# A change to a kernel

A Trainium2 kernel in Tile for eight cores. Each change is traced through the code before it is run; then its result is given, and at the end why.

## The inputs

From the reference program:

~~~python
kernel_name = 'mk_adj_preln_d4_adj_r2_753952'
~~~

The reference program's inputs, by name, type and shape, before any split over the cores:

~~~text
x: bfloat16 [1354, 256]
adj: bfloat16 [1354, 1354]
L0_gnn_Wq: bfloat16 [256, 256]
L0_gnn_bq: bfloat16 [256]
L0_gnn_Wk: bfloat16 [256, 256]
L0_gnn_bk: bfloat16 [256]
L0_gnn_Wv: bfloat16 [256, 256]
L0_gnn_bv: bfloat16 [256]
L1_gnn_W_sa: bfloat16 [256, 256]
L1_gnn_a_sa: bfloat16 [1, 512]
L1_gnn_W_gcnb: bfloat16 [256, 256]
L1_gnn_b_gcnb: bfloat16 [256]
L1_gnn_Wa: bfloat16 [1, 512]
L1_gnn_ba: bfloat16 [1]
L1_gnn_Wb: bfloat16 [1, 512]
L1_gnn_bb: bfloat16 [1]
L2_gnn_W: bfloat16 [256, 256]
L2_gnn_b: bfloat16 [256]
L3_gnn_W: bfloat16 [256, 256]
L3_gnn_U: bfloat16 [256, 256]
~~~

## The kernel

This version passes the check below.

~~~python
import numpy as np
import ml_dtypes
import concourse.bass as bass
from concourse import mybir
BF = mybir.dt.bfloat16
F32 = mybir.dt.float32
AF = mybir.ActivationFunctionType
OP = mybir.AluOpType
AX = mybir.AxisListType
N, D, NC = 1354, 256, 8
Q = 170
NT = (96, 74)
WT = (96, 80)
NCH = (6, 5)
C0 = (0, 6)
C = 11
BIG = 1.0e30
VW = 258
BANKS = ((0, 3), (3, 3), (6, 3), (9, 2))
SBANKS = ((0, 3), (3, 3), (6, 2), (8, 2), (10, 1))
TBANKS = (((0, 5), (5, 5), (10, 1)), ((0, 6), (6, 5)))
ALL = [list(range(NC))]
def input_shard_spec():
    return {}
def _slot_tables():
    pad = np.zeros((128, C), np.float32)
    p = np.arange(128)
    r, a = p // 16, p % 16
    for c in range(5):
        l = 96 + 5 * a + c
        pad[(l >= Q) | (r * Q + l >= N), 6 + c] = -BIG
    own = np.zeros((240, C, Q), np.float32)
    for i in range(Q):
        a_i, c_i = (i // 6, i % 6) if i < 96 else ((i - 96) // 5, 6 + (i - 96) % 5)
        own[112 + a_i, c_i, i] = 1.0
    bf = ml_dtypes.bfloat16
    return pad.astype(bf), own.astype(bf)
def kernel(tc, ins, outs):
    with tc.manual_schedule():
        _body(tc, ins, outs)
def _body(tc, ins, outs):
    nc = tc.nc
    out = outs[0]
    pe, dve, act, pool, sp = nc.tensor, nc.vector, nc.scalar, nc.gpsimd, nc.sync
    pad_np, own_np = _slot_tables()
    pad_d = nc.inline_tensor(pad_np, name="padtab")
    own_d = nc.inline_tensor(own_np, name="owntab")
    pid = sp.partition_id()
    why = "partition_id is 0..7"
    def within(v, lo, hi):
        return nc.s_assert_within(v, lo, hi, skip_runtime_bounds_check_because=why)
    row0 = sp.snap(pid * Q)
    row1 = sp.snap(pid * Q + 96)
    row2 = within(sp.snap(pid * Q + 164 - (pid // 7) * 6), 164, 1348)
    with tc.sbuf_pool(name="sb", bufs=1) as sb, tc.psum_pool(name="ps", bufs=1) as ps:
        def S(shape, dt, name):
            return sb.tile(shape, dt, name=name)
        def bank(name, dt=F32):
            return ps.tile([128, 512 if dt == F32 else 1024], dt, name=name, tag="st", bufs=5)
        def small(name, dt=F32):
            return ps.tile([128, 512 if dt == F32 else 1024], dt, name=name, tag="sm", bufs=3)
        xt = S([96, 2, D], BF, "xt")
        sp.dma_start(out=xt[0:96, 0, :], in_=ins["x"][bass.ds(row0, 96), :])
        sp.dma_start(out=xt[0:68, 1, :], in_=ins["x"][bass.ds(row1, 68), :])
        sp.dma_start(out=xt[68:74, 1, :], in_=ins["x"][bass.ds(row2, 6), :])
        W = {}
        def wtile(nm):
            W[nm] = S([128, 2, D], BF, nm + "_s")
        def loadw(nm, eng):
            if nm not in W:
                wtile(nm)
            eng.dma_start(out=W[nm][:], in_=ins[nm][:, :].rearrange("(k p) f -> p k f", p=128))
        def loadr(nm, n, eng):
            W[nm] = S([1, n], BF, nm + "_s")
            src = ins[nm]
            src = src[:].unsqueeze(0) if len(src.shape) == 1 else src[:, :]
            eng.dma_start(out=W[nm][:], in_=src)
        loadw("L0_gnn_Wq", act)
        loadw("L0_gnn_Wk", act)
        bqc = S([128, 2], BF, "bqc")
        act.dma_start(out=bqc[:], in_=ins["L0_gnn_bq"][:].rearrange("(k p) -> p k", p=128))
        warm_src = S([128, 512], BF, "warm_src")
        dve.memset(warm_src[:], 0.0)
        warm_act = S([1, 2], F32, "warm_act")
        act.activation(warm_act[:, 0:1], warm_src[0:1, 0:1], AF.Exp)
        def warm(n, cols=512):
            w = small("warm")
            for _ in range(n):
                pe.matmul(w[:, 0:cols], warm_src[:, 0:128], warm_src[:, 0:cols], start=True, stop=True)
        loadw("L0_gnn_Wv", act)
        ident = S([128, 128], BF, "ident")
        onesb = S([128, 176], BF, "onesb")
        mhalf = S([128, 2], F32, "mhalf")
        pool.memset(onesb[:], 1.0)
        pool.affine_select(ident[:], onesb[:, 0:128], pattern=[[-1, 128]], compare_op=OP.is_equal,
                           fill=0.0, base=0, channel_multiplier=1)
        pool.memset(mhalf[:], -0.5)
        onesf = S([1, 1], F32, "onesf")
        pool.memset(onesf[:], 1.0)
        ident2 = S([128, 128], BF, "ident2")
        dve.tensor_scalar(ident2[:], ident[:], 2.0, None, OP.mult)
        adjn = S([96, 2, NC * Q], BF, "adjn")
        pool.memset(adjn[:, :, N:NC * Q], 0.0)
        adj = ins["adj"]
        sp.dma_start(out=adjn[0:96, 0, 0:N], in_=adj[bass.ds(row0, 96), :])
        sp.dma_start(out=adjn[0:68, 1, 0:N], in_=adj[bass.ds(row1, 68), :])
        sp.dma_start(out=adjn[68:74, 1, 0:N], in_=adj[bass.ds(row2, 6), :])
        padc = S([128, C], BF, "padc")
        sp.dma_start(out=padc[:], in_=pad_d[:, :])
        loadw("L1_gnn_W_sa", sp)
        loadw("L2_gnn_W", sp)
        bvb = S([96, D], BF, "bvb")
        sp.dma_start(out=bvb[:], in_=ins["L0_gnn_bv"][:].unsqueeze(0).to_broadcast([96, D]))
        wcol = S([128, 3, 4], BF, "wcol")
        loadr("L1_gnn_ba", 1, sp)
        loadr("L1_gnn_bb", 1, sp)
        hn = [S([96, 2, D], BF, f"hn{i}") for i in range(4)]
        yn = S([96, 2, D], BF, "yn")
        ht = {i: S([128, 2, 176], BF, f"ht{i}") for i in (0, 1, 3)}
        gh = [[S([128, NCH[t], VW if i in (0, 3) else D], BF, f"gh{i}{t}") for t in range(2)] for i in range(4)]
        vn = {i: S([96, 2, D], BF, f"vn{i}") for i in (0, 3)}
        gt0 = [S([128, 2, NC, WT[t]], BF, f"gta{t}") for t in range(2)]
        gt3 = [S([128, 2, NC, WT[t]], BF, f"gtd{t}") for t in range(2)]
        go = [S([NT[t], NC, D], BF, f"go{t}") for t in range(2)]
        vn1 = S([96, 2, VW], BF, "vn1")
        gv1 = [S([128, NCH[t], VW], BF, f"gv1{t}") for t in range(2)]
        srn = S([96, 2], F32, "srn")
        gsr = [S([128, NCH[t], 1], F32, f"gsr{t}") for t in range(2)]
        er = S([96, 2], F32, "er")
        rs2 = S([96, 2], F32, "rs2")
        gr2 = [S([128, NCH[t], 1], F32, f"gr2{t}") for t in range(2)]
        dr = S([96, 2], F32, "dr")
        adjb = [S([96, 2, NC, WT[t]], BF, f"adjb{t}") for t in range(2)]
        pool.memset(ht[0][:, :, Q:176], 0.0)
        for t in range(2):
            pool.memset(adjb[1][:, t, :, 74:80], 0.0)
        pool.memset(hn[0][64:96, 1, :], 0.0)
        pool.memset(vn[0][64:96, 1, :], 0.0)
        for t in range(2):
            pool.memset(gh[0][t][:, :, D:VW], 1.0)
        warm(6)
        shared = [g[:, :, 0:D] for gg in gh for g in gg] + [g[:] for g in gt0 + gt3 + go] + [g[:] for g in gv1 + gsr + gr2]
        with tc.collective(replica_groups=ALL, sems=16, shared_outs=shared) as cc:
            sem = list(cc.sems)
            nsem = [0]
            def send(dst, src, pattern, acquire, **sizes):
                s = sem[nsem[0]]
                nsem[0] += 1
                kw = {"sizes": sizes} if sizes else {}
                inc = cc.remote_dma_broadcast_einops(dst, src, remote_sem=s, repeat=pattern, **kw)
                return (s, inc, acquire)
            def send_all(calls):
                s = sem[nsem[0]]
                total, acquires = 0, []
                for f in calls:
                    i0 = nsem[0]
                    _, inc, acq = f()
                    nsem[0] = i0
                    total += inc
                    acquires += acq
                nsem[0] += 1
                return [(s, total, acquires)]
            def arrive(*tokens):
                for s, inc, acquire in tokens:
                    cc.wait_inc(s, inc, acquire=acquire)
            def send_rows(g, h, t):
                w = WT[t]
                return send(g[t][:, :, 0:D], h[0:w, t, :], "R (a c) f -> S (R a) c f", [g[t][:, :, 0:D]], a=16, c=NCH[t])
            def send_t(g, h, t):
                return send(g[t][:], h[:, :, t * 96:t * 96 + WT[t]], "R p k f -> S p k R f", [g[t][:]])
            def key_t(g, k, c):
                t = 0 if c < 6 else 1
                return g[t][:, k].rearrange("p r f -> p (r f)")[:, c - C0[t]::NCH[t]]
            def key_n(g, c):
                t = 0 if c < 6 else 1
                return g[t][:, c - C0[t]]
            ln = {}
            def layernorm(i, src, pre, post, mid=None):
                st, mv, ve, rs, xc = [], [], [], [], []
                ln[i] = (xc, rs)
                for t in range(2):
                    st.append(S([96, 6], F32, f"st{i}{t}"))
                    mv.append(S([96, 2], F32, f"mv{i}{t}"))
                    ve.append(S([96, 1], F32, f"ve{i}{t}"))
                    rs.append(S([96, 1], F32, f"rs{i}{t}"))
                    xc.append(S([96, D], F32, f"xc{i}{t}"))
                def stats(t):
                    dve.bn_stats(st[t][0:NT[t]], src[0:NT[t], t, :])
                def rstd(t):
                    n = NT[t]
                    dve.bn_aggr(mv[t][0:n], st[t][0:n])
                    dve.tensor_scalar(ve[t][0:n], mv[t][0:n, 1:2], 1e-5, None, OP.add)
                    pool.tensor_tensor(rs[t][0:n], ve[t][0:n], mhalf[0:n, 0:1], OP.pow)
                def center(t):
                    n = NT[t]
                    dve.tensor_scalar(xc[t][0:n], src[0:n, t, :], mv[t][0:n, 0:1], 0.0, OP.subtract, OP.max)
                pre(0)
                stats(0)
                rstd(0)
                center(0)
                pre(1)
                stats(1)
                act.mul(hn[i][0:96, 0, :], xc[0][:], rs[0][:])
                send0 = post(0)
                rstd(1)
                if send0:
                    send0()
                center(1)
                if mid:
                    mid()
                dve.tensor_scalar(hn[i][0:74, 1, :], xc[1][0:74], rs[1][0:74], None, OP.mult)
                send1 = post(1)
                if send1:
                    send1()
            def transpose_own(i, t, eng):
                n = NT[t]
                pt = small(f"pt{i}{t}", BF)
                v = pt[:, 0:192].rearrange("p (k f) -> p k f", k=2)
                for k in range(2):
                    pe.transpose(v[:, k, 0:n], hn[i][0:n, t, k * 128:k * 128 + 128], ident[0:n, 0:n])
                dst = ht[i][:, :, t * 96:t * 96 + n]
                if eng is act:
                    act.copy(dst, v[:, :, 0:n])
                else:
                    dve.tensor_copy(dst, v[:, :, 0:n])
            def col_of(row_ap, n, p, off):
                for j in range(n):
                    pe.matmul(p[:, off + j:off + j + 1], row_ap[:, j * 128:(j + 1) * 128], onesb[0:1, 0:1],
                              start=True, stop=True, skip_group_check=True)
            def transpose_w(w, dst, tag, late=False):
                p = small(tag, BF)
                v = p[:, 0:512].rearrange("p (k f) -> p k f", k=2)
                for dk in range(2):
                    for ek in range(2):
                        pe.transpose(v[:, dk, ek * 128:ek * 128 + 128], w[:, ek, dk * 128:dk * 128 + 128], ident[:])
                if late:
                    return lambda: act.copy(dst[:], v)
                act.copy(dst[:], v)
            def matw(lw, rw, dst, scale, tag):
                p = bank(tag)
                v = p[:].rearrange("p (k f) -> p k f", k=2)
                for dk in range(2):
                    for ek in range(2):
                        pe.matmul(v[:, dk, :], lw[:, ek, dk * 128:dk * 128 + 128], rw[:, ek, :],
                                  start=(dk == 0 and ek == 0), stop=(dk == 1 and ek == 1), skip_group_check=True)
                act.mul(dst[:], v, scale)
            def queries(m, hT, t, tag, eng, bias=None):
                n = NT[t]
                p = small(f"{tag}p{t}")
                v = p[:, 0:2 * n].rearrange("p (k f) -> p k f", k=2)
                g = S([128, 2, n], BF, f"{tag}{t}")
                for mk in range(2):
                    for k in range(2):
                        pe.matmul(v[:, mk, :], m[:, k, mk * 128:mk * 128 + 128], hT[:, k, t * 96:t * 96 + n],
                                  start=(mk == 0 and k == 0), stop=(k == 1), skip_group_check=True)
                if bias is None:
                    (act.copy if eng is act else dve.tensor_copy)(g[:], v)
                else:
                    for mk in range(2):
                        if eng is act:
                            act.activation(g[:, mk, :], v[:, mk, :], AF.Identity, bias=bias[:, mk:mk + 1])
                        else:
                            dve.tensor_scalar(g[:, mk, :], v[:, mk, :], bias[:, mk:mk + 1], None, OP.add)
                return g
            def values(i, w, t, p):
                n = NT[t]
                for k in range(2):
                    pe.matmul(p[0:n, t * D:t * D + D], ht[i][:, k, t * 96:t * 96 + n], w[:, k, :],
                              start=(t == 0 and k == 0), stop=(k == 1), skip_group_check=True)
            def values_out(i, t, p, eng):
                n = NT[t]
                (act.copy if eng is act else dve.tensor_copy)(vn[i][0:n, t, :], p[0:n, t * D:t * D + D])
            Wq, Wk = W["L0_gnn_Wq"], W["L0_gnn_Wk"]
            m0 = S([128, 2, D], BF, "m0")
            matw(Wq, Wk, m0, 1.0 / 16.0, "m0p")
            wvT = S([128, 2, D], BF, "wvT")
            c0 = S([128, 2], F32, "c0")
            e_t0, e_h1, e_h2, e_t3 = [], [], [], []
            adjt = S([128, C, Q], BF, "adjt")
            def adj_blocks(t):
                n = NT[t]
                v = adjn[0:n, t, :].rearrange("p (r f) -> p r f", r=NC)
                dve.tensor_copy(adjb[0][0:n, t], v[:, :, 0:96])
                dve.tensor_copy(adjb[1][0:n, t, :, 0:74], v[:, :, 96:Q])
            adjp = [bank(f"adjp{b}", BF) for b in range(4)]
            def adj_tr(b, t):
                c_, nch = BANKS[b]
                n = NT[t]
                for j in range(nch):
                    kt = 0 if c_ + j < 6 else 1
                    src = adjb[kt][0:n, t].rearrange("p r f -> p (r f)")[:, c_ + j - C0[kt]::NCH[kt]]
                    pe.transpose(adjp[b][:, j * Q + t * 96:j * Q + t * 96 + n], src, ident[0:n, 0:n])
            def adj_evac(b, eng):
                c_, nch = BANKS[b]
                d = adjt[:, c_:c_ + nch, :]
                s = adjp[b][:, 0:nch * Q].rearrange("p (c f) -> p c f", f=Q)
                (act.copy if eng is act else dve.tensor_copy)(d, s)
            c0p = small("c0p")
            def post0(t):
                transpose_own(0, t, act)
                if t == 0:
                    wv_out()
                    for m in range(2):
                        for k in range(2):
                            pe.matmul(c0p[:, m:m + 1], Wk[:, k, m * 128:m * 128 + 128], bqc[:, k:k + 1],
                                      start=(m == 0 and k == 0), stop=(m == 1 and k == 1), skip_group_check=True)
                    warm(1)
                else:
                    adj_tr(2, 0)
                    adj_tr(3, 0)
                return lambda: e_t0.append(send_t(gt0, ht[0], t))
            def mid0():
                adj_blocks(0)
                adj_tr(0, 0)
                adj_tr(1, 0)
                warm(1, 256)
            wv_out = transpose_w(W["L0_gnn_Wv"], wvT, "wvp", True)
            warm(2)
            layernorm(0, xt, lambda t: None, post0, mid0)
            adj_blocks(1)
            act.mul(c0[:], c0p[:, 0:2], 1.0 / 16.0)
            adj_tr(0, 1)
            adj_tr(1, 1)
            adj_evac(0, dve)
            adj_evac(1, act)
            g0 = [queries(m0, ht[0], 0, "g0", dve, c0)]
            adj_tr(2, 1)
            adj_tr(3, 1)
            adj_evac(2, dve)
            adj_evac(3, act)
            g0.append(queries(m0, ht[0], 1, "g0", act, c0))
            vp0 = small("vp0")
            for t in range(2):
                values(0, wvT, t, vp0)
            for t in range(2):
                values_out(0, t, vp0, act)
            e_h0 = send_all([lambda t=t: send_rows(gh[0], vn[0], t) for t in range(2)])
            late = ("L1_gnn_W_gcnb", "L3_gnn_W", "L3_gnn_U")
            for nm in late:
                wtile(nm)
                pool.memset(W[nm][:, 0, 0:1], 0.0)
            adjc = S([128, 11, 176], BF, "adjc")
            pool.memset(adjc[:, :, 0:6], 0.0)
            pool.memset(adjc[:, :, 170:176], 1.0)
            pool.memset(adjc[:, 10, :], 0.0)
            ownt = S([128, C, Q], BF, "ownt")
            pool.memset(ownt[:, 0, 0:1], 0.0)
            pool.memset(wcol[:, :, 0:1], 0.0)
            for j, nm in enumerate(("L1_gnn_a_sa", "L1_gnn_Wa", "L1_gnn_Wb")):
                sp.dma_start(out=wcol[:, j, :], in_=ins[nm][:, :].rearrange("o (j p) -> p (o j)", p=128))
            for nm in late:
                loadw(nm, sp)
            loadr("L1_gnn_b_gcnb", D, sp)
            loadr("L2_gnn_b", D, sp)
            sp.dma_start(out=ownt[:], in_=own_d[bass.ds(within(sp.snap(112 - pid * 16), 0, 112), 128), :, :])
            o7 = sp.snap((pid // 7) * 6)
            dst0 = within(sp.snap(6 - o7), 0, 6)
            colv = adj[:, bass.ds(within(sp.snap(row0 - o7), 0, 1184), Q)]
            sp.dma_start(out=adjc[:, 0:10, bass.ds(dst0, Q)],
                         in_=colv[0:1280, :].rearrange("(c p) i -> p c i", p=128))
            sp.dma_start(out=adjc[0:74, 10, bass.ds(dst0, Q)], in_=colv[1280:1354, :])
            for h in (hn[1], hn[2], vn[3]):
                pool.memset(h[64:96, 1, :], 0.0)
            pool.memset(yn[64:96, 1, :], 0.0)
            pool.memset(ht[3][:, :, Q:176], 0.0)
            pool.memset(vn1[64:96, 1, :], 0.0)
            pool.memset(vn1[:, :, D + 1:VW], 0.0)
            pool.memset(srn[:], 0.0)
            pool.memset(rs2[:], 0.0)
            xb = S([96, 2, D], F32, "xb")
            for t in range(2):
                pool.tensor_tensor(xb[0:NT[t], t, :], bvb[0:NT[t], :], xt[0:NT[t], t, :], OP.add)
            def view(tile, t, nch):
                return tile[:, 0:nch * NT[t]].rearrange("p (c f) -> p c f", f=NT[t])
            def open_bank(tag, t, b, lhs, rhs, pads=False):
                c_, nch = TBANKS[t][b]
                n = NT[t]
                st = bank(f"{tag}{t}{b}")
                v = view(st, t, nch)
                pads = pads and c_ + nch > 6
                if pads:
                    pe.matmul(v, ident[:], padc[:, c_:c_ + nch].unsqueeze(2).to_broadcast([128, nch, n]),
                              start=True, stop=False, skip_group_check=True)
                pe.matmul(v, lhs[:], rhs[:, c_:c_ + nch, t * 96:t * 96 + n], start=not pads, stop=False, skip_group_check=True)
                return v
            def softmax(i, s, g, gt):
                pm = [S([128, 2, NT[t]], BF, f"pm{i}{t}") for t in range(2)]
                nm = [S([NT[t], 1], BF, f"nm{i}{t}") for t in range(2)]
                et = [S([128, C, NT[t]], BF, f"et{i}{t}") for t in range(2)]
                def dots(t, b, j0=0, j1=9):
                    c_, nch = TBANKS[t][b]
                    for j in range(j0, min(j1, nch)):
                        for k in range(2):
                            pe.matmul(s[t][b][:, j, :], key_t(gt, k, c_ + j), g[t][:, k, :],
                                      start=False, stop=(j == nch - 1 and k == 1), skip_group_check=True)
                def top(t, b):
                    dve.tensor_reduce(pm[t][:, b, :], s[t][b].rearrange("p c f -> p f c"), AX.X, OP.max)
                def fold():
                    dve.tensor_tensor(pm[0][:, 0, :], s[0][2][:, 0, :], pm[0][:, 0, :], OP.max)
                def flip(t, between=None):
                    p = small(f"mt{i}{t}", BF)
                    for b in range(2):
                        if b and between:
                            between()
                        pe.transpose(p[0:NT[t], b * 128:b * 128 + 128], pm[t][:, b, :], ident[:])
                    return p
                def neg(t, p):
                    dve.tensor_reduce(nm[t][:], p[0:NT[t], 0:256], AX.X, OP.max, negate=True)
                def sub(t, order=range(3)):
                    n = NT[t]
                    for b in order[:len(TBANKS[t])]:
                        nch = TBANKS[t][b][1]
                        pe.matmul(s[t][b], nm[t][:].to_broadcast([n, 128]),
                                  ident[0:n, 0:n].unsqueeze(1).to_broadcast([n, nch, n]),
                                  start=False, stop=True, skip_group_check=True)
                def exp(t, steps=None):
                    for b, j, nch in steps or [(b, 0, nch) for b, (_, nch) in enumerate(TBANKS[t])]:
                        c_ = TBANKS[t][b][0] + j
                        act.activation(et[t][:, c_:c_ + nch, :], s[t][b][:, j:j + nch, :], AF.Exp)
                return et, dots, top, fold, flip, neg, sub, exp
            def rowsum(tag, et, t):
                p = small(tag)
                for c in range(C):
                    pe.matmul(p[0:NT[t], 0:1], et[:, c, :], onesb[:, 0:1], start=(c == 0), stop=(c == C - 1), skip_group_check=True)
                return p
            def gather(p, g, w, chunks, n, q0=0):
                v = p[:, 0:2 * n].rearrange("p (k f) -> p k f", k=2)
                for c in chunks:
                    for k in range(2):
                        pe.matmul(v[:, k, :], key_n(g, c)[:, k * 128:k * 128 + 128], w[:, c, q0:q0 + n],
                                  start=(c == 0 and k == 0), stop=(c == C - 1), skip_group_check=True)
                return v
            def evac(v, n, name, eng):
                u = S([128, 2, n], BF, name)
                (act.copy if eng is act else dve.tensor_copy)(u[:], v)
                return u
            def attend(p, et, g, t, width, chunks=range(C), first=True, last=True):
                n = NT[t]
                for c in chunks:
                    pe.matmul(p[0:n, 0:width], et[t][:, c, :], key_n(g, c)[:, 0:width],
                              start=(c == chunks[0] and first), stop=(c == chunks[-1] and last), skip_group_check=True)
            def attend_t(tag, p, et, g, den, eng):
                n = NT[1]
                v = gather(small(f"{tag}p"), g, et[1], range(C), n)
                dp = rowsum(f"{tag}d", den[1], 1)
                u = evac(v, n, tag, eng)
                for k in range(2):
                    pe.matmul(p[0:n, k * 128:k * 128 + 128], u[:, k, :], ident[:], start=(k == 0), stop=(k == 1), skip_group_check=True)
                return dp[0:n, 0:1]
            def project(p, u, w, t, start=True):
                n = NT[t]
                for k in range(2):
                    pe.matmul(p[0:n, 0:D], u[:, k, :], w[:, k, :], start=(start and k == 0), stop=(k == 1), skip_group_check=True)
            def open0(t, b):
                s0[t][b] = open_bank("s0", t, b, ident2, adjt, True)
            s0 = [[None] * 3, [None] * 2]
            wsT = S([128, 2, D], BF, "wsT")
            whl = S([128, 2, 2], BF, "whl")
            wrb = S([96, D], F32, "wrb")
            at = S([128, C, Q], BF, "at")
            m1 = S([128, C, Q], BF, "m1")
            gb_r = S([1, 2], BF, "gb_r")
            wg = S([128, 4, 3], BF, "wg")
            x1 = S([96, 2, D], F32, "x1")
            rd0 = S([96, 2], F32, "rd0")
            open0(0, 0)
            et0, dots, top, fold, flip, neg, sub, exp = softmax(0, s0, g0, gt0)
            arrive(e_t0[0])
            dots(0, 0)
            top(0, 0)
            open0(0, 2)
            open0(0, 1)
            arrive(e_t0[1])
            dots(0, 2)
            fold()
            dots(0, 1)
            top(0, 1)
            open0(1, 0)
            open0(1, 1)
            dots(1, 0, 0, 3)
            f0 = flip(0)
            neg(0, f0)
            dots(1, 0, 3)
            top(1, 0)
            dots(1, 1)
            top(1, 1)
            sub(0, (2, 0, 1))
            exp(0, ((2, 0, 1), (0, 0, 2), (0, 2, 3), (1, 0, 5)))
            o0 = [bank("o00"), None]
            arrive(*e_h0)
            attend(o0[0], et0, gh[0], 0, D + 1, (10,), last=False)
            f1 = flip(1, lambda: attend(o0[0], et0, gh[0], 0, D + 1, (0,), first=False, last=False))
            neg(1, f1)
            ws_out = transpose_w(W["L1_gnn_W_sa"], wsT, "wsp", True)
            dve.tensor_scalar(at[:], adjt[:], 0.0, None, OP.not_equal)
            dve.tensor_scalar(m1[:], adjt[:], 0.0, BIG, OP.is_equal, OP.mult)
            attend(o0[0], et0, gh[0], 0, D + 1, range(1, 5), first=False, last=False)
            sub(1)
            exp(1)
            ws_out()
            attend(o0[0], et0, gh[0], 0, D + 1, range(5, 10), first=False)
            o0[1] = bank("o01")
            den0 = [o0[0][0:96, D:D + 1], None]
            u0v = gather(small("u01p"), gh[0], et0[1], range(C), 74)
            u0 = evac(u0v, 74, "u01", act)
            wp = small("wlrp")
            for k in range(2):
                pe.matmul(wp[0:96, 0:D], wcol[:, 0, 2 + k:3 + k].to_broadcast([128, 96]), wsT[:, k, :],
                          start=(k == 0), stop=(k == 1), skip_group_check=True)
            act.mul(wrb[:], wp[0:96, 0:D], -0.99)
            dp0 = rowsum("u01d", et0[1], 1)
            for m in range(2):
                for k in range(2):
                    pe.matmul(dp0[:, 8 + m:9 + m], wsT[:, k, m * 128:m * 128 + 128], wcol[:, 0, k:k + 1],
                              start=False, stop=(k == 1), skip_group_check=True)
            for k in range(2):
                pe.matmul(o0[1][0:74, k * 128:k * 128 + 128], u0[:, k, :], ident[:], start=(k == 0), stop=(k == 1), skip_group_check=True)
            den0[1] = dp0[0:74, 0:1]
            act.mul(whl[:, 0, :], dp0[:, 8:10], 0.99)
            act.copy(gb_r[:, 0:1], W["L1_gnn_ba"][:])
            act.copy(gb_r[:, 1:2], W["L1_gnn_bb"][:])
            act.copy(wg[:, :, 0:2], wcol[:, 1:3, :].rearrange("p w j -> p j w"))
            act.copy(wg[:, 2:4, 2], whl[:, 0, :])
            def pre1(t):
                n = NT[t]
                dve.reciprocal(rd0[0:n, t:t + 1], den0[t])
                if t == 1:
                    dot_r(0)
                dve.scalar_tensor_tensor(x1[0:n, t, :], o0[t][0:n, 0:D], rd0[0:n, t:t + 1], xb[0:n, t, :], OP.mult, OP.add)
            def key_score(t):
                n = NT[t]
                dve.tensor_tensor(srn[0:n, t:t + 1], dr[0:n, t:t + 1], ln[1][1][t][0:n], OP.mult)
            def scaled_values(t):
                n = NT[t]
                act.activation(er[0:96, t:t + 1], srn[0:96, t:t + 1], AF.Exp, scale=1.0 / 99.0)
                p = small(f"vp1{t}")
                for k in range(2):
                    pe.matmul(p[0:n, 0:D], ht[1][:, k, t * 96:t * 96 + n], W["L1_gnn_W_sa"][:, k, :], start=(k == 0), stop=(k == 1))
                act.mul(vn1[0:n, t, 0:D], p[0:n, 0:D], er[0:n, t:t + 1])
            def post1(t):
                if t == 0:
                    dve.scalar_tensor_tensor(whl[:, 1, :], dp0[:, 8:10], 0.99, whl[:, 0, :], OP.mult, OP.subtract)
                    act.copy(cnt[0:1, 0, 0:Q], cnt_p[0:1, 0:Q])
                    e_h1.append(send_rows(gh[1], hn[1], t))
                    transpose_own(1, t, act)
                    open_b()
                    slope(0)
            slb = bank("slb")
            def slope(t):
                n = NT[t]
                for hl in range(2):
                    for k in range(2):
                        pe.matmul(slb[:, t * 96:t * 96 + n], whl[:, hl, k:k + 1].to_broadcast([128, 128]), ht[1][:, k, t * 96:t * 96 + n],
                                  start=(hl == 0 and k == 0), stop=(hl == 1 and k == 1), skip_group_check=True)
            dot_s = S([96, D], F32, "dot_s")
            def dot_r(t):
                n = NT[t]
                dve.scalar_tensor_tensor(dot_s[0:n, :], ln[1][0][t][0:n], 1.0, wrb[0:n, :], OP.mult, OP.mult, accum_out=dr[0:n, t:t + 1])
            cnt_p = small("cntp")
            for c in range(C):
                pe.matmul(cnt_p[0:1, 0:Q], onesb[:, 0:1], at[:, c, :], start=(c == 0), stop=(c == C - 1), skip_group_check=True)
            cnt = S([1, 2, 176], F32, "cnt")
            pool.memset(cnt[:], 1.0)
            b2f = S([1, D], F32, "b2f")
            pool.tensor_copy(b2f[:], W["L2_gnn_b"][:])
            pbb = bank("pb")
            pb = [pbb[:, 0:D], pbb[:, D:2 * D]]
            def open_b():
                for t in range(2):
                    n = NT[t]
                    pe.matmul(pb[t][0:n, :], onesb[0:1, 0:n], W["L1_gnn_b_gcnb"][:, :], start=(t == 0), stop=False, skip_group_check=True)
            e_s = []
            ac = S([128, 11, 176], BF, "ac")
            def ac_part(a, b):
                dve.tensor_scalar(ac[:, a:b, :], adjc[:, a:b, :], 0.0, None, OP.not_equal)
            def mid1():
                key_score(0)
                scaled_values(0)
                dot_r(1)
                key_score(1)
                e_s.extend(send_all([lambda t=t: send(gsr[t][:], srn[0:WT[t], t:t + 1], "R (a c) f -> S (R a) c f", [gsr[t][:]], a=16, c=NCH[t])
                                     for t in range(2)]))
            layernorm(1, x1, pre1, post1, mid1)
            e_h1.append(send_rows(gh[1], hn[1], 1))
            tt_p = bank("ttp")
            arrive(e_h1[0])
            gather(tt_p, gh[1], adjt, range(0, 1), Q)
            ac_part(0, 6)
            transpose_own(1, 1, dve)
            ac_part(6, 11)
            gather(tt_p, gh[1], adjt, range(1, 3), Q)
            slope(1)
            scaled_values(1)
            pool.tensor_copy(vn1[:, :, D], er[:])
            e_v1 = [send(gv1[t][:], vn1[0:WT[t], t, :], "R (a c) f -> S (R a) c f", [gv1[t][:]], a=16, c=NCH[t]) for t in range(2)]
            x1h = S([96, 2, D], F32, "x1h")
            for t in range(2):
                n = NT[t]
                pool.tensor_scalar(x1h[0:n, t, :], x1[0:n, t, :], 0.5, None, OP.add)
            gather(tt_p, gh[1], adjt, range(3, 6), Q)
            arrive(e_h1[1])
            ttv = gather(tt_p, gh[1], adjt, range(6, C), Q)
            wk = S([128, C, Q], F32, "wk")
            et1 = S([128, C, Q], BF, "et1")
            def span(x, t, b):
                c_, nch = TBANKS[t][b]
                return x[t][:, c_:c_ + nch, :]
            arrive(*e_s)
            pa = [bank("pa0"), bank("pa1")]
            def attend1(t, chunks):
                n = NT[t]
                for c in chunks:
                    pe.matmul(pa[t][0:n, 0:D + 1], et1[:, c, t * 96:t * 96 + n], key_n(gv1, c)[:, 0:D + 1],
                              start=(c == 0), stop=(c == C - 1), skip_group_check=True)
            def branch_b(t):
                n = NT[t]
                for k in range(2):
                    pe.matmul(pb[t][0:n, :], tt[:, k, t * 96:t * 96 + n], W["L1_gnn_W_gcnb"][:, k, :],
                              start=False, stop=(k == 1), skip_group_check=True)
            def scores1(b):
                c_, nch = SBANKS[b]
                for c in range(c_, c_ + nch):
                    kt = 0 if c < 6 else 1
                    dve.scalar_tensor_tensor(wk[:, c, :], slb[:, 0:Q], gsr[kt][:, c - C0[kt], :], m1[:, c, :], OP.subtract, OP.max)
            s3 = S([128, C, Q], BF, "s3")
            def s3_bank(b):
                c_, nch = BANKS[b]
                dve.tensor_tensor(s3[:, c_:c_ + nch, :], ownt[:, c_:c_ + nch, :], adjt[:, c_:c_ + nch, :], OP.add)
            def exp1(b):
                c_, nch = SBANKS[b]
                act.activation(et1[:, c_:c_ + nch, :], wk[:, c_:c_ + nch, :], AF.Exp, scale=-1.0)
            def rank_one(t, chunks):
                n = NT[t]
                for c in chunks:
                    for k in range(2):
                        pe.matmul(u1v[:, k, :], key_n(gv1, c)[:, k * 128:k * 128 + 128], et1[:, c, 96:Q],
                                  start=(c == 0 and k == 0), stop=(c == C - 1), skip_group_check=True)
            gth = S([96, 4], F32, "gth")
            el = S([96, 2], F32, "el")
            gate_p = small("gatep")
            u1p = small("u1p")
            u1v = u1p[:, 0:148].rearrange("p (k f) -> p k f", k=2)
            yb = [S([96, D], F32, f"yb{t}") for t in range(2)]
            y1 = S([96, 2, D], F32, "y1")
            th = [S([96, D], F32, f"th{t}") for t in range(2)]
            x2 = S([96, 2, D], F32, "x2")
            ca = S([96, 2], F32, "ca")
            def gates_own(t):
                n = NT[t]
                for k in range(2):
                    pe.matmul(gate_p[0:n, t * 4:t * 4 + 3], ht[1][:, k, t * 96:t * 96 + n], wg[:, 2 + k, :],
                              start=(t == 0 and k == 0), stop=False, skip_group_check=True)
                pe.matmul(gate_p[0:n, t * 4:t * 4 + 2], onesb[0:1, 0:n], gb_r[:], start=False, stop=False, skip_group_check=True)
            def gates_sum(t):
                n = NT[t]
                for k in range(2):
                    pe.matmul(gate_p[0:n, t * 4:t * 4 + 2], tt[:, k, t * 96:t * 96 + n], wg[:, k, 0:2],
                              start=False, stop=(k == 1), skip_group_check=True)
            def y_b(t):
                n = NT[t]
                act.mul(yb[t][0:n, :], pb[t][0:n, :], gth[0:n, 2 * t + 1:2 * t + 2])
            def scale_a(t, den):
                n = NT[t]
                dve.tensor_scalar(ca[0:n, t:t + 1], den, el[0:n, t:t + 1], gth[0:n, 2 * t:2 * t + 1], OP.add, OP.mult)
                dve.reciprocal(ca[0:n, t:t + 1], ca[0:n, t:t + 1])
            def y_a(t):
                n = NT[t]
                dve.scalar_tensor_tensor(y1[0:n, t, :], pa[t][0:n, 0:D], ca[0:n, t:t + 1], yb[t][0:n, :], OP.mult, OP.add)
            def squash(t):
                n = NT[t]
                act.activation(th[t][0:n, :], y1[0:n, t, :], AF.Tanh, scale=0.5)
            scores1(0)
            scores1(1)
            scores1(2)
            for t in range(2):
                gates_own(t)
            exp1(0)
            tt = evac(ttv, Q, "tts", act)
            exp1(1)
            arrive(e_v1[0])
            attend1(0, range(0, 3))
            for t in range(2):
                gates_sum(t)
            branch_b(0)
            attend1(0, range(3, 6))
            exp1(2)
            scores1(3)
            exp1(3)
            scores1(4)
            exp1(4)
            for t in range(2):
                n = NT[t]
                dve.tensor_scalar(gth[0:n, 2 * t:2 * t + 1], gate_p[0:n, 4 * t:4 * t + 1], -60.0, None, OP.max)
            for t in range(2):
                n = NT[t]
                act.activation(gth[0:n, 2 * t + 1:2 * t + 2], gate_p[0:n, 4 * t + 1:4 * t + 2], AF.Tanh, scale=0.5)
                act.activation(el[0:n, t:t + 1], gate_p[0:n, 4 * t + 2:4 * t + 3], AF.Exp, scale=1.0 / 99.0)
                act.activation(gth[0:n, 2 * t:2 * t + 1], gth[0:n, 2 * t:2 * t + 1], AF.Exp, scale=-1.0)
            s3_bank(0)
            for t in range(2):
                n = NT[t]
                dve.tensor_scalar(gth[0:n, 2 * t + 1:2 * t + 2], gth[0:n, 2 * t + 1:2 * t + 2], 0.5, 0.5, OP.mult, OP.add)
                dve.tensor_scalar(el[0:n, t:t + 1], el[0:n, t:t + 1], 1e-5, None, OP.mult)
                dve.tensor_scalar(gth[0:n, 2 * t:2 * t + 1], gth[0:n, 2 * t:2 * t + 1], 1.0, None, OP.add)
            arrive(e_v1[1])
            attend1(0, range(6, 8))
            branch_b(1)
            y_b(0)
            attend1(0, range(8, C))
            rank_one(1, range(0, C))
            den1 = small("den1")
            for c in range(C):
                pe.matmul(den1[0:74, 0:1], et1[:, c, 96:Q], key_n(gv1, c)[:, D:D + 1], start=(c == 0), stop=(c == C - 1), skip_group_check=True)
            scale_a(0, pa[0][0:96, D:D + 1])
            y_a(0)
            y_b(1)
            u1 = evac(u1v, 74, "u1", act)
            squash(0)
            for k in range(2):
                pe.matmul(pa[1][0:74, k * 128:k * 128 + 128], u1[:, k, :], ident[:], start=(k == 0), stop=(k == 1), skip_group_check=True)
            scale_a(1, den1[0:74, 0:1])
            w3T = S([128, 2, D], BF, "w3T")
            warm(1)
            w3_out = transpose_w(W["L3_gnn_W"], w3T, "w3p", True)
            deg4 = small("deg4")
            for t in range(2):
                n = NT[t]
                for c in range(11):
                    pe.matmul(deg4[0:n, t:t + 1], ac[:, c, 6 + t * 96:6 + t * 96 + n], onesb[:, 0:1],
                              start=(t == 0 and c == 0), stop=(c == 10), skip_group_check=True)
            warm(5)
            st2, mv2, ve2 = [[S([96, w], F32, f"{nm}2{t}") for t in range(2)] for nm, w in (("st", 6), ("mv", 2), ("ve", 1))]
            def x2_of(t):
                n = NT[t]
                dve.scalar_tensor_tensor(x2[0:n, t, :], th[t][0:n, :], 0.5, x1h[0:n, t, :], OP.mult, OP.add)
            def stats2(t):
                dve.bn_stats(st2[t][0:NT[t]], x2[0:NT[t], t, :])
            def rows2(t):
                n, w = NT[t], WT[t]
                dve.bn_aggr(mv2[t][0:n], st2[t][0:n])
                dve.tensor_scalar(hn[2][0:n, t, :], x2[0:n, t, :], mv2[t][0:n, 0:1], 0.0, OP.subtract, OP.max)
                dve.tensor_scalar(ve2[t][0:n], mv2[t][0:n, 1:2], 1e-5, None, OP.add)
                def scales():
                    pool.tensor_tensor(rs2[0:n, t:t + 1], ve2[t][0:n], mhalf[0:n, 0:1], OP.pow)
                    return send(gr2[t][:], rs2[0:w, t:t + 1], "R (a c) f -> S (R a) c f", [gr2[t][:]], a=16, c=NCH[t])
                e_h2.extend(send_all([lambda: send_rows(gh[2], hn[2], t), scales]))
            x2_of(0)
            y_a(1)
            squash(1)
            w3_out()
            stats2(0)
            rows2(0)
            x2_of(1)
            stats2(1)
            rows2(1)
            t1T = S([128, 2, D], BF, "t1T")
            matw(W["L3_gnn_U"], w3T, t1T, 1.0, "t1p")
            o2 = [bank("o20"), bank("o21")]
            for t in range(2):
                pe.matmul(o2[t][0:NT[t], 0:D], cnt[0:1, 0, t * 96:t * 96 + NT[t]], b2f[:], start=True, stop=False, skip_group_check=True)
            warm(1, 256)
            rdeg = S([96, 2], F32, "rdeg")
            for t in range(2):
                dve.reciprocal(rdeg[0:NT[t], t:t + 1], deg4[0:NT[t], t:t + 1])
            s3_bank(1)
            u2p = [small("u2p0"), small("u2p1")]
            ats = S([128, C, Q], BF, "ats")
            u2v = [None, None]
            def scale_keys(c, eng):
                r = gr2[0 if c < 6 else 1][:, c - C0[0 if c < 6 else 1], :]
                if eng is act:
                    act.mul(ats[:, c, :], at[:, c, :], r)
                else:
                    dve.tensor_scalar(ats[:, c, :], at[:, c, :], r, None, OP.mult)
            def sum_keys(t, chunks):
                u2v[t] = gather(u2p[t], gh[2], ats, chunks, NT[t], t * 96)
            arrive(e_h2[0])
            for c in range(0, 6):
                scale_keys(c, act if c > 3 else dve)
                for t in range(2):
                    sum_keys(t, range(c, c + 1))
            arrive(e_h2[1])
            for c in range(6, C):
                scale_keys(c, act if c > 8 else dve)
                sum_keys(0, range(c, c + 1))
            sum_keys(1, range(6, C))
            for b in (2, 3):
                s3_bank(b)
            nb3 = S([128, C, Q], BF, "nb3")
            dve.tensor_scalar(nb3[:], s3[:], 0.0, -BIG, OP.is_le, OP.mult)
            u2 = [evac(u2v[0], 96, "u20", act), evac(u2v[1], 74, "u21", act)]
            for t in range(2):
                project(o2[t], u2[t], W["L2_gnn_W"], t, False)
            m3 = S([128, 2, D], BF, "m3")
            matw(t1T, w3T, m3, 1.0, "m3p")
            x3 = S([96, 2, D], F32, "x3")
            def pre3(t):
                n = NT[t]
                dve.scalar_tensor_tensor(x3[0:n, t, :], o2[t][0:n, 0:D], rdeg[0:n, t:t + 1], x2[0:n, t, :], OP.mult, OP.add)
            g3 = []
            def post3(t):
                transpose_own(3, t, act)
                if t == 0:
                    s3b[1].append(open_bank("s3", 1, 1, ident, nb3))
                    warm(1, 256)
                else:
                    warm(2, 256)
                g3.append(queries(m3, ht[3], t, "g3", act if t == 0 else dve))
                if t == 0:
                    warm(1)
                return lambda: e_t3.append(send_t(gt3, ht[3], t))
            s3b = [[open_bank("s3", 0, b, ident, nb3) for b in range(3)], [open_bank("s3", 1, 0, ident, nb3)]]
            warm(3)
            layernorm(3, x3, pre3, post3)
            vp3 = small("vp3")
            for t in range(2):
                values(3, W["L3_gnn_W"], t, vp3)
            for t in range(2):
                values_out(3, t, vp3, act)
            e_h3 = send_all([lambda t=t: send_rows(gh[3], vn[3], t) for t in range(2)])
            et3, dots, top, fold, flip, neg, sub, exp = softmax(3, s3b, g3, gt3)
            arrive(e_t3[0])
            dots(0, 0)
            top(0, 0)
            dots(1, 0)
            top(1, 0)
            arrive(e_t3[1])
            dots(0, 2)
            fold()
            dots(0, 1)
            top(0, 1)
            dots(1, 1)
            warm(1)
            f0 = flip(0)
            top(1, 1)
            neg(0, f0)
            warm(1)
            f1 = flip(1)
            neg(1, f1)
            warm(1)
            sub(0, (2, 0, 1))
            spans = (((10, 1), (0, 2), (2, 3), (5, 2), (7, 3)), ((0, 6), (6, 5)))
            def exps(t):
                for c_, nch in spans[t]:
                    b, off = (0, 0) if c_ < 5 or t == 1 and c_ < 6 else (2, 10) if t == 0 and c_ == 10 else (1, TBANKS[t][1][0])
                    act.activation(et3[t][:, c_:c_ + nch, :], s3b[t][b][:, c_ - off:c_ - off + nch, :], AF.Exp)
            exps(0)
            sub(1)
            es3 = [[S([128, nch, NT[t]], BF, f"es3{t}{b}") for b, (c_, nch) in enumerate(spans[t])] for t in range(2)]
            def weigh(t, b):
                c_, nch = spans[t][b]
                dve.tensor_tensor(es3[t][b][:], et3[t][:, c_:c_ + nch, :], s3[:, c_:c_ + nch, t * 96:t * 96 + NT[t]], OP.mult)
            arrive(*e_h3)
            rd3 = S([96, 2], F32, "rd3")
            o3 = [bank("o30"), bank("o31"), bank("o32")]
            den3 = small("den3")
            half = (S([128, 3, 96], BF, "half0"), S([128, 5, 74], BF, "half1"))
            def sum3(t, e, start=False, stop=False):
                pe.matmul(den3[0:NT[t], t:t + 1], e, onesb[:, 0:1], start=start, stop=stop, skip_group_check=True)
            def rden3(t):
                dve.reciprocal(rd3[0:NT[t], t:t + 1], den3[0:NT[t], t:t + 1])
            for b, (c_, nch) in enumerate(spans[0]):
                weigh(0, b)
                for c in ((10, 0, 1), (), (2, 3), (), ())[b]:
                    sum3(0, et3[0][:, c, :], start=(c == 10))
                if b == 4:
                    dve.tensor_tensor(half[0][:], et3[0][:, 4:7, :], et3[0][:, 7:10, :], OP.add)
                for j in range(nch):
                    c = c_ + j
                    if c == 8:
                        for i in range(3):
                            sum3(0, half[0][:, i, :], stop=(i == 2))
                    pe.matmul(o3[0][0:96, 0:D], es3[0][b][:, j, :], key_n(gh[3], c)[:, 0:D],
                              start=(c == 10), stop=(c == 9), skip_group_check=True)
            exps(1)
            u3p = [small("u3p0"), small("u3p1")]
            weigh(1, 0)
            weigh(1, 1)
            pool.tensor_tensor(half[1][:], et3[1][:, 0:5, :], et3[1][:, 5:10, :], OP.add)
            rden3(0)
            for k in range(2):
                for b, (c_, nch) in enumerate(spans[1]):
                    for j in range(nch):
                        c = c_ + j
                        pe.matmul(u3p[k][:, 0:74], key_n(gh[3], c)[:, k * 128:k * 128 + 128], es3[1][b][:, j, :],
                                  start=(c == 0), stop=(c == C - 1), skip_group_check=True)
            sum3(1, et3[1][:, 10, :])
            for c in range(5):
                sum3(1, half[1][:, c, :], stop=(c == 4))
            u3 = [S([128, 74], BF, f"u3{k}") for k in range(2)]
            for k in range(2):
                act.copy(u3[k][:], u3p[k][:, 0:74])
            for k in range(2):
                pe.matmul(o3[1 + k][0:74, 0:128], u3[k][:], ident[:], start=True, stop=True)
            dve.scalar_tensor_tensor(yn[0:96, 0, :], o3[0][0:96, 0:D], rd3[0:96, 0:1], x3[0:96, 0, :], OP.mult, OP.add)
            e_y = [send(go[0][:], yn[0:96, 0, :], "R p f -> S p R f", [go[0][:]])]
            rden3(1)
            for k in range(2):
                at_k = slice(k * 128, k * 128 + 128)
                dve.scalar_tensor_tensor(yn[0:74, 1, at_k], o3[1 + k][0:74, 0:128], rd3[0:74, 1:2], x3[0:74, 1, at_k], OP.mult, OP.add)
            e_y.append(send(go[1][:], yn[0:74, 1, :], "R p f -> S p R f", [go[1][:]]))
            lo, hi = 0, 96
            for t in range(2):
                arrive(e_y[t])
                sp.dma_start(out=out[0:1190, :].rearrange("(r l) f -> l r f", l=Q)[lo:hi], in_=go[t][:, 0:7, :])
                last = 96 if t == 0 else 68
                act.dma_start(out=out[1190 + lo:1190 + lo + last, :], in_=go[t][0:last, 7, :])
                lo, hi = 96, Q
~~~

## The check

Each version is built for the chip and then run in the instruction-level simulator with its race detector on. The run must end, and the outputs must be finite and agree with the reference within bounds. A version can fail by a data race, a semaphore race, a deadlock, NaN or inf, wrong values, a read of memory that it has not written, or a refusal by the build. The simulator fills memory that was never written with NaN and refuses most reads of bytes that still belong to an earlier tile. Tile gives a tile its slot at its first write; tiles of one tag take their slots in the order in which the code first writes them, while other ready work may be reordered; a deadlock over slots is found when the kernel is built.

## Change 1, to the kernel above

~~~diff
--- before.py
+++ after.py
@@ -344,7 +344,6 @@
             pool.memset(adjc[:, :, 170:176], 1.0)
             pool.memset(adjc[:, 10, :], 0.0)
             ownt = S([128, C, Q], BF, "ownt")
-            pool.memset(ownt[:, 0, 0:1], 0.0)
             pool.memset(wcol[:, :, 0:1], 0.0)
             for j, nm in enumerate(("L1_gnn_a_sa", "L1_gnn_Wa", "L1_gnn_Wb")):
                 sp.dma_start(out=wcol[:, j, :], in_=ins[nm][:, :].rearrange("o (j p) -> p (o j)", p=128))
@@ -352,7 +351,6 @@
                 loadw(nm, sp)
             loadr("L1_gnn_b_gcnb", D, sp)
             loadr("L2_gnn_b", D, sp)
-            sp.dma_start(out=ownt[:], in_=own_d[bass.ds(within(sp.snap(112 - pid * 16), 0, 112), 128), :, :])
             o7 = sp.snap((pid // 7) * 6)
             dst0 = within(sp.snap(6 - o7), 0, 6)
             colv = adj[:, bass.ds(within(sp.snap(row0 - o7), 0, 1184), Q)]
@@ -597,6 +595,8 @@
             for t in range(2):
                 n = NT[t]
                 pool.tensor_scalar(x1h[0:n, t, :], x1[0:n, t, :], 0.5, None, OP.add)
+            pool.tensor_copy(ownt[0:74, 0, 0:1], x1h[0:74, 1, 0:1])
+            sp.dma_start(out=ownt[:], in_=own_d[bass.ds(within(sp.snap(112 - pid * 16), 0, 112), 128), :, :])
             gather(tt_p, gh[1], adjt, range(3, 6), Q)
             arrive(e_h1[1])
             ttv = gather(tt_p, gh[1], adjt, range(6, C), Q)
@@ -696,7 +696,6 @@
                 act.activation(gth[0:n, 2 * t + 1:2 * t + 2], gate_p[0:n, 4 * t + 1:4 * t + 2], AF.Tanh, scale=0.5)
                 act.activation(el[0:n, t:t + 1], gate_p[0:n, 4 * t + 2:4 * t + 3], AF.Exp, scale=1.0 / 99.0)
                 act.activation(gth[0:n, 2 * t:2 * t + 1], gth[0:n, 2 * t:2 * t + 1], AF.Exp, scale=-1.0)
-            s3_bank(0)
             for t in range(2):
                 n = NT[t]
                 dve.tensor_scalar(gth[0:n, 2 * t + 1:2 * t + 2], gth[0:n, 2 * t + 1:2 * t + 2], 0.5, 0.5, OP.mult, OP.add)
@@ -779,6 +778,7 @@
                 scale_keys(c, act if c > 3 else dve)
                 for t in range(2):
                     sum_keys(t, range(c, c + 1))
+            s3_bank(0)
             arrive(e_h2[1])
             for c in range(6, C):
                 scale_keys(c, act if c > 8 else dve)
~~~

### Trace

1. Hunks in order.
 - Hunk 1 removes `pool.memset(ownt[:, 0, 0:1], 0.0)`: one column of `ownt`, [128, 11, 170] BF, SBUF pool `sb`, bufs=1, own tag.
 - Hunk 2 removes the sp DMA of `own_d` into `ownt`, which stood between `loadr("L2_gnn_b", D, sp)` and `o7 = sp.snap(...)`.
 - Hunk 3 adds, after the `x1h` loop, `pool.tensor_copy(ownt[0:74, 0, 0:1], x1h[0:74, 1, 0:1])` and the same sp DMA.
 - Hunk 4 removes `s3_bank(0)` between the gate activations and the gate arithmetic on dve.
 - Hunk 5 adds `s3_bank(0)` after the first `scale_keys` loop, before `arrive(e_h2[1])`.

2. Is the new copy legal? Its input is F32 [74, 1] in SBUF, its output BF [74, 1] in SBUF; both start at partition 0. GpSimd touches no PSUM here. `ownt[0:74, 0, 0:1]` and `x1h[0:74, 1, 0:1]` both reduce to [74, 1]. The dtype conversion is the same kind as `pool.tensor_copy(vn1[:, :, D], er[:])`, F32 into BF. The operand rules are met.

3. Are the source bytes written? For t=1, n=74: `pool.tensor_scalar(x1h[0:n, t, :], x1[0:n, t, :], 0.5, None, OP.add)` writes `x1h[0:74, 1, 0:256]`, covering column 0 of partitions 0..73. That is the preceding pool instruction. Core k handles partitions 16k..16k+15 in both, and Tile adds its semaphore for the read in any case. `x1[0:74, 1, :]` comes from `pre1(1)` inside `layernorm(1, ...)`, earlier in the text.

4. Does the placeholder value survive? The DMA writes `ownt[:]`, all 128 x 11 x 170 elements, after the copy. This is a write after write on column 0 of partitions 0..73, which Tile tracks and turns into a wait of sp on pool. After landing, every element holds the table. The window start 112 - 16*pid runs from 112 (pid 0) through 64 (pid 3) to 0 (pid 7); with 128 rows it ends at 240, the table height.

5. Does any reader of `ownt` precede the write? The only reader is `s3_bank(b)`: `dve.tensor_tensor(s3[...], ownt[...], adjt[...], OP.add)`. Calls are now (0) after the first `scale_keys` loop, (1) after `rdeg`, and (2), (3) later. All follow the DMA in the text. `def s3_bank` comes after the new DMA too, but `ownt` is created at its old place by `S(...)`, so the name exists. With the memset gone, the slot is first taken by the pool copy; tag `ownt` is alone in it, so nothing contends.

6. Are all of `s3` written before use? Bank 0 covers chunks 0..2, bank 1 3..5, bank 2 6..8, bank 3 9..10. `dve.tensor_scalar(nb3[:], s3[:], 0.0, -BIG, OP.is_le, OP.mult)` follows `for b in (2, 3)`, so all four are written by then. `weigh` reads `s3` later still. No other reader sits between the old and new places of `s3_bank(0)`.

7. Can the delayed DMA close a cycle on sp? Under `tc.manual_schedule()` queue order follows the text. The sp wait needs pool's copy, which needs `x1h`, hence `x1` on dve, hence layer 0's exchanges `e_t0`, `e_h0`. What sp does after: only the output DMAs, after `arrive(e_y[t])`. What sp did before: the `adjc`, `wcol`, late weight and bias loads, whose readers no longer sit behind anything new. The question is whether any send runs on sp or pool. If sends issue from pool, `e_v1` stands before the `x1h` ops, and the added copy waits only on pool's own previous result. If from sp, sends `e_h2`, `e_y` would stand behind a DMA issue waiting on local `x1`; `x1` needs only layer-0 data, already sent. No cycle either way. Which queue issues sends is not printed.

8. dve side: `s3_bank(0)` sits behind `arrive(e_h2[0])` scaling for c=0..3 and before c=6. It waits on the `ownt` DMA, which needs nothing from dve beyond `x1`. Peers wait on this core's `e_h2` sends, issued earlier through `rows2`. No wait returns to dve.

9. Waits removed with the blocks: the old memset ordered the DMA after a pool instruction; the new copy does the same. Old `s3_bank(0)` waited on `adjt` writes from dve and act. Later dve reads of `adjt` have their own tracking. `pid` and `row0` snaps are untouched; `snap(112 - pid * 16)` just moves, with one live register later.

10. Weighing: SBUF size is unchanged, PSUM untouched, no collective semaphore order altered. The riskiest access is the DMA into `ownt` after the placeholder copy, closed by whole-tile coverage and the tracked write order before `s3_bank(1)` and `s3_bank(0)`. One reordering note: bank 1 is now produced first, with disjoint chunks 3..5. The expectation is a pass.

Verdict before the run: it passes the check (chance of passing: 93 in 100).

### Result

The version passed the check.

## Why change 1 passed

A near version read memory that it had not written, or went out of bounds:

~~~text
concourse.bass_interp.WorkerFailure: Worker process crashed during simulation: 1 (exit code 1), 5 (exit code 1), 6 (exit code 1)
Worker 1 raised RuntimeError: Attempt to read data for sbuf tensor x1h_627 (id: 117) accessed memory that's partially uninitialized
(The other workers' errors are in this exception's `raised`, and on stderr.)
~~~

From that version to this one:

~~~diff
--- before.py
+++ after.py
@@ -596,5 +596,5 @@
                 n = NT[t]
                 pool.tensor_scalar(x1h[0:n, t, :], x1[0:n, t, :], 0.5, None, OP.add)
-            pool.tensor_copy(ownt[0:96, 0, 0:1], x1h[0:96, 1, 0:1])
+            pool.tensor_copy(ownt[0:74, 0, 0:1], x1h[0:74, 1, 0:1])
             sp.dma_start(out=ownt[:], in_=own_d[bass.ds(within(sp.snap(112 - pid * 16), 0, 112), 128), :, :])
             gather(tt_p, gh[1], adjt, range(3, 6), Q)
~~~

The easiest place to break is the added `pool.tensor_copy(ownt[0:74, 0, 0:1], x1h[0:74, 1, 0:1])`. `x1h` is [96, 2, D], but the loop before it writes only `x1h[0:n, t, :]`, and n is `NT[1]` = 74 for t = 1. No printed line writes rows 74 to 95 of `x1h[:, 1, :]`. The copy stops at row 74, so each element it reads was written by `pool.tensor_scalar(x1h[0:n, t, :], ...)`.

The near version differs in this line alone: it read `x1h[0:96, 1, 0:1]`, that is 22 rows with no writer. Its message names tensor `x1h_627` as "partially uninitialized", which fits those rows. The rule that decides comes from the check: most reads of memory never written are refused, the near version's copy among them.

The rest holds from the code. The DMA rewrites all of `ownt[:]` after the copy, so the placeholder column does not remain. Its window of 128 rows starts between 0 and 112, inside the table's 240. The only reader, `s3_bank`, is called only after that DMA, and the four calls cover chunks 0 to 10 before `nb3` reads `s3[:]`.

On a chip. No chip run of this version is shown, and a pass in the simulator leaves that open.

The trace in hindsight. The forecast was right. Step 3 decided it: it counted the rows written by `x1h[0:74, 1, 0:256]` against the rows read.

Step 10 is right that bank 1 is now produced first: `s3_bank(0)` now stands after the first `scale_keys` loop, while `s3_bank(1)` stands after `rdeg`, before that loop. The same step names the DMA as riskiest; the near version broke at the copy's source instead.

Step 8 is false in "needs nothing from dve beyond `x1`": on pool the added copy stands behind `pool.tensor_copy(vn1[:, :, D], er[:])`, and `er` needs `srn`, which dve writes in `key_score`. Those dve instructions stand before `s3_bank(0)`, so its conclusion holds. Step 9 is false in "waited on `adjt` writes from dve and act": `s3_bank(0)` reads chunks 0 to 2, which `adj_evac(0, dve)` alone writes. Step 7 left open which queue issues sends; the pass settles that no deadlock arose in the simulator.

To carry over. When a one-column copy is added to order a later DMA, check that its source rows match the rows written in that half of a tile whose two halves have different heights (here 96 and 74).
